# A change to a kernel

A Trainium2 kernel in Tile. Each change is traced through the code before it is run; then its result is given, and at the end why.

## The inputs

From the reference program:

~~~python
kernel_name = 'mk_gnn_resnorm_d1_gnn_160_9e9229'
def setup_inputs(seed: int = 0):
    np.random.seed(seed)
    _w = jnp.asarray
    def _rec_inputs():
        import jax
        import jax.numpy as jnp
        _gk = jax.random.key(seed)
        x = -1.686e-05 + 1 * jax.random.normal(jax.random.fold_in(_gk, 1), (50000, 160), jnp.float32)
        _s = jax.random.randint(jax.random.fold_in(_gk, 2), (800000,), 0, 50000, jnp.int32)
        _d = jax.random.randint(jax.random.fold_in(_gk, 3), (800000,), 0, 50000, jnp.int32)
        _loop = jnp.arange(50000, dtype=jnp.int32)
        src = jnp.concatenate([_s, _d, _loop])
        dst = jnp.concatenate([_d, _s, _loop])
        _o = jnp.argsort(dst, stable=True)
        src = src[_o]
        dst = dst[_o]
        edge_attr_4 = (-0.000107899 + 1.00008 * jax.random.normal(jax.random.fold_in(_gk, 11), (1650000, 4), jnp.float32))
        return x, src, dst, edge_attr_4
    x, src, dst, edge_attr_4 = _rec_inputs()
    def _L0_gnn_setup():
        import jax, jax.numpy as jnp
        import numpy as np
        N, E = (50000, 800000)
        MUL0, MUL1 = (64, 32)
        D = MUL0 + 3 * MUL1
        INV3 = float(1.0 / np.sqrt(3.0))
        INV6 = float(1.0 / np.sqrt(6.0))
        C0 = float(1.0 / np.sqrt(MUL0 + MUL1))
        C1 = float(np.sqrt(3.0 / (MUL0 + 2 * MUL1)))
        LIN_S = float(1.0 / np.sqrt(MUL0))
        LIN_V = float(1.0 / np.sqrt(MUL1))
        key = jax.random.key(seed)
        ks = jax.random.split(key, 10)
        x = jax.random.normal(ks[0], (N, D), dtype=jnp.float32)
        sh = jax.random.normal(ks[1], (E, 4), dtype=jnp.float32)
        edge_index = jax.random.randint(ks[2], (2, E), 0, N, dtype=jnp.int64)
        W1 = jax.random.normal(ks[3], (MUL0, MUL0), dtype=jnp.float32)
        W2 = jax.random.normal(ks[4], (MUL1, MUL0), dtype=jnp.float32)
        W3 = jax.random.normal(ks[5], (MUL0, MUL1), dtype=jnp.float32)
        W4 = jax.random.normal(ks[6], (MUL1, MUL1), dtype=jnp.float32)
        W5 = jax.random.normal(ks[7], (MUL1, MUL1), dtype=jnp.float32)
        Ws = jax.random.normal(ks[8], (MUL0, MUL0), dtype=jnp.float32)
        Wv = jax.random.normal(ks[9], (MUL1, MUL1), dtype=jnp.float32)
        return {'x': x, 'sh': sh, 'W1': W1, 'W2': W2, 'W3': W3, 'W4': W4, 'W5': W5, 'Ws': Ws, 'Wv': Wv, 'edge_index': edge_index}
    _L0_gnn_all = _L0_gnn_setup()
    _L0_gnn_in = {k: v for k, v in _L0_gnn_all.items() if k in ('W1', 'W2', 'W3', 'W4', 'W5', 'Ws', 'Wv', )}
    del _L0_gnn_all
    return {
        "x": x,
        "src": src,
        "dst": dst,
        "edge_attr_4": edge_attr_4,
        "L0_gnn_W1": _L0_gnn_in["W1"],
        "L0_gnn_W2": _L0_gnn_in["W2"],
        "L0_gnn_W3": _L0_gnn_in["W3"],
        "L0_gnn_W4": _L0_gnn_in["W4"],
        "L0_gnn_W5": _L0_gnn_in["W5"],
        "L0_gnn_Ws": _L0_gnn_in["Ws"],
        "L0_gnn_Wv": _L0_gnn_in["Wv"],
    }
~~~

## The kernel

This version passes the check below. Parts that the changes do not touch are left out, as marked.

~~~python
import math
from collections import deque
from contextlib import ExitStack
from functools import partial
import concourse.bass as bass
import concourse.tile as tile
from concourse import mybir
from concourse._compat import with_exitstack
from concourse.bass import ds
from concourse.masks import make_identity
F32 = mybir.dt.float32
I32 = mybir.dt.int32
BF16 = mybir.dt.bfloat16
U8 = mybir.dt.uint8
AF = mybir.ActivationFunctionType
ALU = mybir.AluOpType
AX = mybir.AxisListType
ET = mybir.EngineType
PSUM = bass.MemoryType.PSUM
LANDED = mybir.DependencyInfo(mybir.DependencyClass.Sync, mybir.DependencyReason.DATA)
P = 128
MUL0, MUL1 = 64, 32
D = MUL0 + 3 * MUL1
NK = 4
EPS = 1e-5
HALF = 0.5
# ... lines 27 to 30 left out
LIN_S = 1.0 / math.sqrt(MUL0)
LIN_V = 1.0 / math.sqrt(MUL1)
W = 32
QG = P // W
FB = P // NK
ND = D // FB
PG = 3
SG = 21
HEAD = 63
BP = 2
SB = 4
RP = 128
RS = 16
KM = 31
AHEAD = 3
SUMS = 3
def plan(n_nodes, n_edges):
    nblk = 125
    assert n_nodes % nblk == 0
    assert W == FB
    nb = n_nodes // nblk
    again = 9
    per_unit = P * n_nodes / n_edges
# ... lines 54 to 57 left out
    row = group * P + math.floor(per_unit * group * (1 - n_nodes / n_edges))
# ... lines 59 to 66 left out
def tile_gnn_resnorm(ctx: ExitStack, tc: tile.TileContext, x, src, dst, attr, W1, W2, W3, W4, W5, Ws, Wv, out, n_edges):
    nc = tc.nc
    N = x.shape[0]
    NBLK, NB, GA, G, NU, NG, L, NH, NR, FAR = plan(N, n_edges)
    EH = NH * G * P
    degree = n_edges / N
    const = ctx.enter_context(tc.tile_pool(name="const", bufs=1))
    dram = ctx.enter_context(tc.tile_pool(name="dram", bufs=1, space=bass.MemoryType.DRAM))
    ident = const.tile([P, P], F32, name="ident")
    make_identity(nc, ident)
    eps_t = const.tile([P, 1], F32, name="eps_t")
    nc.gpsimd.memset(eps_t, EPS * HALF * HALF)
    slots = const.tile([P, P], F32, name="slots")
    nc.gpsimd.iota(slots, pattern=[[1, P]], base=0, channel_multiplier=0, allow_small_or_imprecise_dtypes=True)
    BVd = dram.tile([D, NK * D], F32, name="BVd")
    BWk = const.tile([P, ND, D], F32, name="BWk")
    more = const.tile([1, 2], I32, name="more")
# ... lines 84 to 86 left out
    def weights(wp, psum):
        BS = wp.tile([MUL0, NK, D], F32, name="BS")
        BV = wp.tile([MUL1, 3, NK, D], F32, name="BV")
# ... lines 90 to 92 left out
        for name, w in (("W1", W1), ("W2", W2), ("W3", W3), ("W4", W4), ("W5", W5), ("Ws", Ws), ("Wv", Wv)):
            wsb[name] = wp.tile(list(w.shape), F32, name=name)
            nc.scalar.dma_start(wsb[name], w)
        def product(a, b):
            ra, ca = wsb[a].shape
            cb = wsb[b].shape[1]
            pt = psum.tile([ca, ra], F32, name="pt", tag="misc")
            nc.tensor.transpose(pt, wsb[a], ident[:ra, :ra])
            at = wp.tile([ca, ra], F32, name=f"{a}T")
            nc.vector.tensor_copy(at, pt)
            pp = psum.tile([ra, cb], F32, name="pp", tag="misc")
            nc.tensor.matmul(pp, at, wsb[b], start=True, stop=True)
            return pp
        def vec(rows, i):
            return rows[:, MUL0:D].rearrange("p (w i) -> p w i", i=3)[:, :, i]
# ... lines 108 to 127 left out
    def norm1(pool, ph, xt, n):
        y = pool.tile([P, D], F32, name="y")
        nc.vector.scalar_tensor_tensor(y[:n], ph, 0.0, xt, op0=ALU.max, op1=ALU.add)
        st = pool.tile([P, 6], F32, name="st")
        nc.vector.bn_stats(st[:n], y[:n])
        mv = pool.tile([P, 2], F32, name="mv")
        nc.vector.bn_aggr(mv[:n], st[:n])
        return y, mv
    def norm2(pool, mv, n):
        rstd = pool.tile([P, 1], F32, name="rstd")
        nc.scalar.activation(rstd[:n], mv[:n, 1:2], AF.Sqrt, bias=eps_t[:n])
        return rstd
    def norm3(o, y, mv, rstd, n):
        nc.vector.reciprocal(rstd[:n], rstd[:n])
        nc.vector.tensor_scalar(o[:n], y[:n], mv[:n, 0:1], rstd[:n], op0=ALU.subtract, op1=ALU.mult)
        return o
    def near(g):
        p = g * G * P
        return p / degree if p <= EH else EH / degree + (p - EH) / (degree - 1)
    nblocks = math.ceil(N / P)
    S = SB * P
# ... lines 149 to 154 left out
    NSC = math.ceil(NG / SG)
# ... lines 156 to 161 left out
    NSEG = seg_of[-1] + 1
    assert seg_of == sorted(seg_of) and set(seg_of) == set(range(NSEG)) and NSEG * S >= nblocks * P
    TW = max(h - k * S for h, k in zip(high, seg_of)) + W
    first_of = [seg_of.index(k) for k in range(NSEG)]
    last_of = [max(g for g in range(NG) if low[g] < (b + 1) * P) for b in range(nblocks)]
    with tc.tile_pool(name="once", bufs=1) as once, tc.tile_pool(name="raw", bufs=2) as rawp, \
            tc.tile_pool(name="idx", bufs=2) as idxp, tc.tile_pool(name="rows", bufs=4) as rowp, \
            tc.tile_pool(name="hots", bufs=1) as hotp, tc.tile_pool(name="ops", bufs=AHEAD + 1) as op, tc.tile_pool(name="sums", bufs=2) as sump, \
            tc.tile_pool(name="ring", bufs=2) as ringp, tc.tile_pool(name="node", bufs=6) as np_, \
            tc.tile_pool(name="ahead", bufs=6) as aheadp, \
            tc.tile_pool(name="psC", bufs=1, space=PSUM) as psC, tc.tile_pool(name="psK", bufs=1, space=PSUM) as psK, \
            tc.tile_pool(name="psP", bufs=1, space=PSUM) as psP, tc.tile_pool(name="psA", bufs=SUMS, space=PSUM) as psA, \
            tc.tile_pool(name="psM", bufs=1, space=PSUM) as psM, ExitStack() as later_pools:
        spotp, ownp = (later_pools.enter_context(tc.tile_pool(name=name, bufs=bufs))
                       for name, bufs in (("spot", 3), ("own", 2)))
        extremes = once.tile([P, 2, NSC], F32, name="extremes")
        count_ = once.tile([1, SG], F32, name="count")
        nc.gpsimd.iota(count_, pattern=[[1, SG]], base=0, channel_multiplier=0, allow_small_or_imprecise_dtypes=True)
        dev = once.tile([1, SG], F32, name="dev")
        nc.vector.memset(dev, 0.0)
        bank = psC.tile([P, 4, P], F32, name="bank")
        slotsP = bank[:, 0, :]
        nc.vector.tensor_copy(slotsP, slots)
        shareP, sumP = bank[:, 3, 64:64 + NK], bank[:, 3, 96:96 + BP * P // W]
        dq = nc.sync
        begun = []
        def load(s):
            g0 = s * SG
            ng = min(NG, g0 + SG) - g0
            u0, f0 = (g0 * G, g0) if s + 1 < NSC else ((g0 + ng) * G - P, g0 + ng - W)
            at = (g0 * G - u0, g0 - f0, ng)
            def fetch(to, what, c):
                rows = what.rearrange("(u i q) -> i u q", u=P, i=NK)
                dq.dma_start(to, rows)
            def fetch_first(to, what, c):
                firsts = what.rearrange("(g q) -> g q", g=W)[:, 0:1]
                with nc.allow_non_contiguous_dma(reason="one number of each group"):
                    dq.dma_start(to, firsts.unsqueeze(0).to_broadcast([NK, W, 1]))
            if g0 >= NH:
                C = 2 + NK
                if s * SG > NH:
                    f0 = g0 + ng - W
                    at = (at[0], g0 - f0, ng)
                p0, q0 = u0 * P - EH, f0 * G * P - EH
                r6 = rawp.tile([P, NK * W * C], F32, name="raw").rearrange("p (b e c) -> p b e c", b=NK, e=W)
                fd = rawp.tile([P, 1], F32, name="fd")
                fetch_first(fd, edges[0, q0 * C + 1:(q0 + W * G * P) * C + 1], C)
                fetch(r6.rearrange("p b e c -> p b (e c)"), edges[0, p0 * C:(p0 + P * P) * C], C)
                return s, at, None, None, fd, r6[:, :, :, 0:2].rearrange("p b e c -> p c b e"), r6[:, :, :, 2:]
            e, f = slice(u0 * P, (u0 + P) * P), slice(f0 * G * P, (f0 + W) * G * P)
            raw = rawp.tile([P, NK * W * (2 + NK)], F32, name="raw")
            ri = raw.bitcast(I32)[:, :2 * NK * W].rearrange("p (c b e) -> p c b e", c=2, b=NK)
            ra = raw[:, 2 * NK * W:].rearrange("p (b e k) -> p b e k", b=NK, e=W)
            fi = rawp.tile([P, 1], I32, name="fi")
            fetch(ri[:, 0], src1[e].rearrange("e o -> (e o)"), 1)
            fetch(ri[:, 1], dst1[e].rearrange("e o -> (e o)"), 1)
            fetch_first(fi, dst1[f].rearrange("e o -> (e o)"), 1)
            fetch(ra.rearrange("p b e k -> p b (e k)"), attr[e].rearrange("e k -> (e k)"), NK)
            return s, at, ri, fi, None, None, ra
        def cast(loaded):
            s, at, ri, fi, fd, ef, af = loaded
            if ri is not None:
                ef = rawp.tile([P, 2, NK, W], F32, name="rf")
                fd = rawp.tile([P, 1], F32, name="ff")
                if s == 0:
                    nc.vector.tensor_copy(ef[:, 0], ri[:, 0])
                nc.scalar.copy(fd, fi)
                begun.append(nc.scalar.copy(ef[:, 1:], ri[:, 1:]) if s == 0 else nc.scalar.copy(ef, ri))
            return s, at, fd, ef, af
        sources = [once.tile([P, P], I32, name=f"sources{i}") for i in range(2)]
        def clip_sources(s, n, us):
            si = sources[s % 2]
            begun.append(nc.vector.tensor_scalar(si[:, :n], bank[:, 1, us], 0.0, float(N - 1), op0=ALU.max, op1=ALU.min))
            tc.declare_no_dep(begun[-1].ins, group=f"gathered{s % 2}", reason="VectorE has turned the sums of their rows")
            return si
        def turned(a, b):
            return bank[:, 1 + a:1 + b, :].rearrange("p c (l b) -> p c b l", b=NK)
        spot_of, spots_of, ring = {}, {}, {}
        def aim(s, ng, baseB):
# ... lines 241 to 243 left out
            center = idxp.tile([1, SG], I32, name="center")
            nc.vector.tensor_scalar(center, count_, each, near(g0) + (gs.start - g0) * each, op0=ALU.mult, op1=ALU.add)
            to = idxp.tile([1, SG], F32, name="to")
            nc.vector.scalar_tensor_tensor(to[:, :ng], center[:, :ng], float(-off), baseB[0:1, :ng], op0=ALU.add, op1=ALU.max)
            nc.vector.scalar_tensor_tensor(to[:, :ng], center[:, :ng], float(off), to[:, :ng], op0=ALU.add, op1=ALU.min)
            off_ = idxp.tile([1, SG], F32, name="off_")
            nc.vector.tensor_tensor(off_[:, :ng], baseB[0:1, :ng], to[:, :ng], op=ALU.not_equal)
            nc.vector.tensor_tensor(dev[:, :ng], dev[:, :ng], off_[:, :ng], op=ALU.add)
            spot = spotp.tile([1, SG], I32, name="spot")
# ... lines 253 to 257 left out
        def find(g):
            if g not in spot_of:
                s, u = g // SG, g % SG
                n = min(math.ceil(SG / 2), SG - u, NG - g)
                _, v = nc.values_load_multi_w_load_instructions(
                    spots_of[s][0:1, u:u + n], engines=[ET.DVE], min_val=0, max_val=TW - W,
                    skip_runtime_bounds_check_because="held within bounds")
                for i in range(n):
                    k = seg_of[g + i]
                    spot_of[g + i] = nc.s_assert_within(v[i], low[g + i] - k * S, high[g + i] - k * S,
                                                        skip_runtime_bounds_check_because="held within bounds")
            return spot_of.pop(g)
        def place(cast_):
# ... lines 271 to 277 left out
            baseB = idxp.tile([P, W], F32, name="baseB")
# ... lines 279 to 286 left out
            pk = psK.tile([P, NK, P], F32, name="pk")
# ... lines 288 to 291 left out
            rel = idxp.tile([P, P], F32, name="rel")
# ... lines 293 to 299 left out
        def gather(s, placed, u, n):
            xg = rowp.tile([P, PG * G, D], F32, name="xg")
            for j in range(n):
                tc.add_to_no_dep_group(f"gathered{s % 2}", nc.gpsimd.indirect_dma_start(
                    out=xg[:, j, :], out_offset=None, in_=x,
                    in_offset=bass.IndirectOffsetOnAxis(ap=placed[0][:, u + j:u + j + 1], axis=0)).ins)
            return [xg[:, j, :] for j in range(n)]
        def spread(placed, u, n):
            si, rel, pk = placed
            hot = hotp.tile([P, PG * G, W], F32, name="hot")
            nc.vector.tensor_tensor(hot[:, :n], slotsP[:, 0:W].unsqueeze(1).to_broadcast([P, n, W]),
                                    rel[:, u:u + n].unsqueeze(2).to_broadcast([P, n, W]), op=ALU.is_equal)
            ha = op.tile([P, PG * G, NK, W], F32, name="ha")
            nc.vector.tensor_tensor(ha[:, :n], hot[:, :n].unsqueeze(2).to_broadcast([P, n, NK, W]),
                                    pk[:, :, u:u + n].rearrange("p k u -> p u k").unsqueeze(3)
                                    .to_broadcast([P, n, NK, W]), op=ALU.mult)
            return ha
        written = {"misc": [], "ps": []}
        def fresh(kind):
            written[kind].append([])
        def wrote(kind, ins):
            ws = written[kind]
            for old in ws[-1 - SUMS] if kind == "ps" and len(ws) > SUMS else []:
                tc.declare_no_dep(ins.ins, old, reason="its reader has waited for it")
            ws[-1].append(ins.ins)
            return ins
        def group_sums(p, rows, ha):
            ps = psA.tile([P, PG, D], F32, name="ps")
            fresh("ps")
            for j, xr in enumerate(rows):
                mm = nc.tensor.matmul(ps[:, j // G, :], ha[:, j].rearrange("p k w -> p (k w)"), xr,
                                      start=j % G == 0, stop=j % G == G - 1)
                if j % G == 0:
                    wrote("ps", mm)
                else:
                    written["ps"][-1].append(mm.ins)
                yield ps
        def turn_sums(p, ps):
            s, g, ng = pairs[p]
            at = sump.tile([P, PG, ND, W], F32, name="sums")
# ... lines 340 to 350 left out
        C = 2 + NK
        npacks = math.ceil(NR / RP)
        real = math.ceil((n_edges - EH) / L)
        LW = math.ceil(L / W) * W
        def row_start(r):
            lo, hi = (math.floor(r * L * (1 - 1 / degree)) - 2 * FAR - 2, math.ceil(r * L * (1 - 1 / degree)) + 2 * FAR + 2)
            return (max(lo, 0), hi if r else 0), (max(math.floor((EH + r * L) / degree) - FAR - 2, 0),
                                                  math.ceil((EH + r * L) / degree) + FAR + 2)
        edges = dram.tile([1, (row_start(NR - 1)[0][1] + L) * C], F32, name="edges")
        selves = dram.tile([1, (row_start(NR - 1)[1][1] + W) * NK], F32, name="selves")
# ... lines 361 to 363 left out
        def row_table(tmp):
            raw = tmp.tile([npacks, RP + 1], I32, name="raw")
            at = tmp.tile([npacks, RP + 1], F32, name="at")
            node = tmp.tile([npacks, RP + 1], F32, name="node")
            whole = tmp.tile([npacks, RP + 1], I32, name="whole")
# ... lines 369 to 377 left out
            zeros = tmp.tile([P, nz * NK], F32, name="zeros")
# ... lines 379 to 401 left out
        def pack(c):
# ... lines 403 to 407 left out
            def read():
                T["pri"] = pri = packp.tile([P, 2, L + 1], I32, name="pri")
                T["pra"] = pra = packp.tile([P, LW, NK], F32, name="pra")
                dq.dma_start(pri[:n, 0, :L], src1[e].rearrange("(r e) o -> r (e o)", e=L))
                dq.dma_start(pri[:n, 1, :L], dst1[e].rearrange("(r e) o -> r (e o)", e=L))
                dq.dma_start(pri[:n, 1, L:], dst1[e0 + L:e0 + L + n * L].rearrange("(r e) o -> r (e o)", e=L)[:, 0:1])
                dq.dma_start(pra[:n, :L].rearrange("r e k -> r (e k)"), attr[e].rearrange("(r e) k -> r (e k)", e=L))
            def begin():
                T["prow"] = rows = packp.tile([P, L + 1, C], F32, name="prow")
# ... lines 417 to 419 left out
                T["marks"] = psP.tile([P, 1024], F32, name="marks")
                T["cum"] = packp.tile([P, L + 1], F32, name="cum")
                T["hit"] = packp.tile([P, L], F32, name="hit")
                T["mine"] = packp.tile([P, W, NK], F32, name="mine")
# ... lines 424 to 428 left out
            def count(h, a, e):
                rows, m, cum, hit = T["prow"], T["marks"][:n], T["cum"], T["hit"][:, a:e]
                q = slice(0, e - a)
                nc.scalar.copy(m[:, q], T["pri"][:n, 0, a:e])
                nc.vector.tensor_tensor(hit[:n, q], m[:, q], rows[:n, a:e, 1], op=ALU.is_equal)
                nc.vector.tensor_tensor(m[:, q], m[:, q], rows[:n, a + 1:e + 1, 1], op=ALU.not_equal)
                nc.vector.tensor_tensor(m[:, q], m[:, q], hit[:n, q], op=ALU.mult)
                nc.vector.tensor_tensor_scan(cum[:n, a + 1:e + 1], m[:, q], limit[:n].to_broadcast([n, e - a]),
                                             cum[:n, a:a + 1], op0=ALU.add, op1=ALU.min)
            def mark(h, a, e):
                rows, m, cum, far = T["prow"], T["marks"][:n], T["cum"], T["far"]
                q = slice(0, e - a)
                nc.vector.scalar_tensor_tensor(m[:, q], cum[:n, a:e], float(KM), m[:, q], op0=ALU.is_lt, op1=ALU.mult)
                nc.vector.scalar_tensor_tensor(far[:n, a:e], m[:, q], 0.0, cum[:n, a + 1:e + 1],
                                               op0=ALU.is_equal, op1=ALU.mult)
                nc.vector.tensor_tensor(m[:, q], m[:, q], cum[:n, a + 1:e + 1], op=ALU.mult)
            def examine(h, a, e):
                rows, m, wk = T["prow"], T["marks"][:n], T["hit"][:, a:e]
                q = slice(0, e - a)
                col = slice(c, c + 1)
                nc.vector.scalar_tensor_tensor(wk[:n, q], rows[:n, a:e, 1], rows[:n, 0, 1:2], m[:, q],
                                               op0=ALU.subtract, op1=ALU.subtract)
                nc.vector.scalar_tensor_tensor(wk[:n, q], wk[:n, q], 1.0, m[:, q], op0=ALU.add, op1=ALU.mult)
                nc.vector.tensor_reduce(packed[:n, 0, col], wk[:n, q], axis=AX.X, op=ALU.min)
                nc.vector.tensor_reduce(packed[:n, 1, col], wk[:n, q], axis=AX.X, op=ALU.max)
            def aim(h, a, e):
                m, to = T["marks"][:n], T["hit"].bitcast(I32)[:n, a:e]
                q = slice(0, e - a)
                nc.vector.tensor_tensor(to, place_[:n, a:e], m[:, q], op=ALU.subtract)
                nc.vector.tensor_scalar(to, to, W - 1, W, op0=ALU.bitwise_and, op1=ALU.bitwise_or)
                nc.vector.scalar_tensor_tensor(to, m[:, q], 0.0, to, op0=ALU.is_gt, op1=ALU.mult)
            for h, (a, e_) in enumerate(halves):
                steps += [partial(f, h, a, e_) for f in (count, mark, examine, aim)]
            def close():
                rows, cum = T["prow"], T["cum"]
                nc.vector.scalar_tensor_tensor(counts[:n, 0, c:c + 1], cum[:n, L:L + 1], rows[:n, 0, 1:2], rows[:n, L, 1:2],
                                               op0=ALU.add, op1=ALU.subtract)
                f = max(0, min(n, real - 1 - r0))
                if f:
                    nc.vector.tensor_copy(counts[:f, 1, c:c + 1], cum[:f, L:L + 1])
# ... lines 469 to 487 left out
            def moves(far, what, all_):
                bits = KM.bit_length()
                for b in range(bits):
                    yield from shift(b, T[far].bitcast(I32), T[what], b == bits - 1 and not all_)
            def pick(a, e):
                m = T["marks"][:n, 0:e - a]
                nc.vector.tensor_scalar(m, T["hit"].bitcast(I32)[:n, a:e], float(W), None, op0=ALU.is_equal)
                pra = T["pra"][:n, a:e]
                nc.vector.tensor_tensor(pra, pra, m.unsqueeze(2).to_broadcast([n, e - a, NK]), op=ALU.mult)
            def collect():
                nc.vector.tensor_reduce(T["mine"][:n], T["pra"][:n].rearrange("p (m w) k -> p w k m", w=W),
                                        axis=AX.X, op=ALU.add)
# ... lines 500 to 526 left out
            def put(mem, at, what):
                size = 4 * what.shape[1] * what.shape[2]
                dq.dma_start(mem[ds(at, size)].rearrange("(o f) -> o f", o=1),
                             what.bitcast(U8).rearrange("p e c -> p (e c)"))
            def stored():
                rows_stored[0] = r0 + n
            for head, j in [(False, j) for j in range(RS)] + [(True, 0)]:
                steps.append(partial(store, head, j))
            return steps + [stored]
        def rows_of(b):
            nb = min(P, N - b * P)
            return nb, slice(b * P, b * P + nb)
        def together(b):
            bs = list(range(b // BP * BP, min(nblocks, b // BP * BP + BP)))
            return bs if all(rows_of(i)[0] == P for i in bs) else [b]
        def ahead(bs):
            nb = rows_of(bs[0])[0]
            n0, n1 = rows_of(bs[0])[1].start, rows_of(bs[-1])[1].stop
            xt = aheadp.tile([P, BP, D], F32, name="xt")
            dq.dma_start(xt[:nb, :len(bs)], x[n0:n1, :].rearrange("(h n) d -> n h d", h=len(bs)))
            mv = np_.tile([P, BP, 2], F32, name="mv")
            return [(xt, mv, h) for h in range(len(bs))]
        def begin_segment(k):
            ring[k] = ringp.tile([P, ND, TW], F32, name="ring")
            own = own_blocks(k)
            end = min((own[-1][-1] + 1) * P, nblocks * P) - k * S if own else 0
            (nc.vector if k else nc.gpsimd).memset(ring[k][:, :, end:], 0.0)
        def own_blocks(k):
            if min((k + 1) * S, N) <= row_start(0)[1][0]:
                return []
            return [list(range(b, min(b + BP, nblocks))) for b in range(k * SB, min((k + 1) * SB, nblocks), BP)]
        def ask_own(k, bs, got):
            n0, n1 = rows_of(bs[0])[1].start, rows_of(bs[-1])[1].stop
            assert rows_stored[0] == NR or row_start(rows_stored[0])[1][0] >= n1
            n = n1 - n0
            nq = next(q for q in range(math.ceil(n / W), n + 1) if n % q == 0)
            m = n // nq
            assert nq <= BP * P // W
            xr = ownp.tile([P, BP * P // W, D], F32, name="xr")
            sa = ownp.tile([P, BP * P // W, NK], F32, name="sa")
            got.extend((xr, sa, nq))
            mine = x[n0:n1, :].rearrange("(w q) d -> w (q d)", q=nq)
            shares = selves[0, n0 * NK:n1 * NK].rearrange("(w f) -> w f", w=m)
            if m == W:
                dq.dma_start(xr[:, :nq].rearrange("p q d -> p (q d)"), mine.unsqueeze(0).to_broadcast([NK, W, nq * D]))
                dq.dma_start(sa[:, :nq].rearrange("p q k -> p (q k)"),
                             shares.unsqueeze(0).to_broadcast([NK, W, nq * NK]))
                return
            nc.vector.memset(xr[:, :nq], 0.0)
            nc.vector.memset(sa[:, :nq], 0.0)
            for part in range(NK):
                r = slice(part * W, part * W + m)
                dq.dma_start(xr[r, :nq].rearrange("p q d -> p (q d)"), mine)
                dq.dma_start(sa[r, :nq].rearrange("p q k -> p (q k)"), shares)
        def set_own(k, bs, got):
            xr, sa, nq = got
            nc.vector.tensor_tensor(sa[:, :nq], sa[:, :nq], shareP.unsqueeze(1).to_broadcast([P, nq, NK]), op=ALU.mult)
            nc.vector.tensor_reduce(sumP[:, :nq], sa[:, :nq], axis=AX.X, op=ALU.add)
            nc.vector.tensor_tensor(xr[:, :nq], xr[:, :nq], sumP[:, :nq].unsqueeze(2).to_broadcast([P, nq, D]), op=ALU.mult)
            c0 = bs[0] * P - k * S
            c1 = (bs[-1] + 1) * P - k * S
            assert c0 + nq * W <= TW
            nc.vector.transpose(ring[k][:, :, c0:c0 + nq * W].rearrange("p b (w q) -> p q b w", q=nq),
                                xr[:, :nq].rearrange("p q (b f) -> p q b f", f=FB))
            if c0 + nq * W < c1:
                nc.vector.memset(ring[k][:, :, c0 + nq * W:c1], 0.0)
        products = {}
        def block(b, xt, mv, h):
            nb, row = rows_of(b)
            k, c0 = b // SB, b % SB * P
            bs = together(b)
            if b == bs[0]:
                products[b] = psM.tile([P, BP, D], F32, name="phb", tag="misc")
                fresh("misc")
            ph = products[bs[0]]
            for i in range(ND):
                wrote("misc", nc.tensor.matmul(ph[:nb, h], ring[k][:, i, c0:c0 + nb], BWk[:, i, :],
                                               start=i == 0, stop=i == ND - 1))
                yield 1
            if b != bs[-1]:
                return
            n = len(bs)
            y = xt[:nb, :n]
            nc.vector.scalar_tensor_tensor(y, ph[:nb, :n], 0.0, y, op0=ALU.max, op1=ALU.add)
            st = np_.tile([P, BP, 6], F32, name="st")
            for i in range(n):
                nc.vector.bn_stats(st[:nb, i], y[:, i])
            for i in range(n):
                nc.vector.bn_aggr(mv[:nb, i], st[:nb, i])
        pairs = [(s, g, min(PG, NG - g, (s + 1) * SG - g)) for s in range(NSC)
                 for g in range(s * SG, min(NG, (s + 1) * SG), PG)]
        ones = once.tile([P, P], F32, name="ones")
        nc.vector.memset(ones, 1.0)
# ... lines 620 to 625 left out
        for _ in placing:
            pass
        first_ones = [begun[0].ins, begun[1].ins, begun[-2].ins, begun[-1].ins]
        strayed = once.tile([P, 2], F32, name="strayed")
        nc.vector.memset(strayed, 0.0)
        spots = once.tile([npacks, 2 * RP], I32, name="spots")
        limit = once.tile([P, 1], F32, name="limit")
        nc.vector.memset(limit, float(KM))
        quarter = once.tile([P, NK], F32, name="quarter")
        of_k = once.tile([P, NK], F32, name="of_k")
        nc.gpsimd.iota(quarter, pattern=[[-W, NK]], base=0, channel_multiplier=1, allow_small_or_imprecise_dtypes=True)
        nc.vector.tensor_scalar(of_k, quarter, 0.0, None, op0=ALU.is_ge)
        nc.vector.scalar_tensor_tensor(shareP, quarter, float(W), of_k, op0=ALU.is_lt, op1=ALU.mult)
        none = once.tile([P, 1], I32, name="none")
        nc.vector.memset(none, 0)
        packed = once.tile([P, 2, npacks], F32, name="packed")
        counts = once.tile([P, 2, npacks], F32, name="counts")
# ... lines 643 to 645 left out
        place_ = once.tile([P, L], F32, name="place")
        nc.gpsimd.iota(place_, pattern=[[1, L]], base=1, channel_multiplier=0, allow_small_or_imprecise_dtypes=True)
        later = {}
        tasks, credit = deque(), [0.0]
        def after_pair(p, f, *args):
            later.setdefault(p, []).append((f, args))
        def hand_over(p):
            for f, args in later.pop(p, []):
                tasks.append((f, args))
        def work(more_):
            credit[0] = min(credit[0] + more_, more_)
            while tasks and credit[0] > 0:
                if isinstance(tasks[0], tuple):
                    f, args = tasks[0]
                    tasks[0] = f(*args) or iter(())
                cost = next(tasks[0], None)
                if cost is None:
                    tasks.popleft()
                else:
                    credit[0] -= cost
        of_nodes, rstds = {}, {}
        def do_ahead(b):
            bs = together(b)
            if b == bs[0]:
                of_nodes.update(zip(bs, ahead(bs)))
        def do_block(b):
            yield from block(b, *of_nodes[b])
        def do_root(b):
            bs = together(b)
            if b == bs[-1]:
                n, (_, mv, _) = rows_of(b)[0], of_nodes[b]
                rstds[b] = np_.tile([P, BP], F32, name="rstd")
                nc.scalar.activation(rstds[b][:n, :len(bs)], mv[:n, :len(bs), 1], AF.Sqrt, bias=eps_t[:n])
        def do_store(b):
            bs = together(b)
            if b == bs[-1]:
                n, rstd = rows_of(b)[0], rstds.pop(b)
                nc.vector.reciprocal(rstd[:n, :len(bs)], rstd[:n, :len(bs)])
                for i in bs:
                    xt, mv, h = of_nodes[i]
                    nc.vector.tensor_scalar(xt[:n, h], xt[:n, h], mv[:n, h, 0:1], rstd[:n, h:h + 1],
                                            op0=ALU.subtract, op1=ALU.mult)
        def do_send(b):
            bs = together(b)
            if b == bs[-1]:
                n0, n1 = rows_of(bs[0])[1].start, rows_of(b)[1].stop
                xt = of_nodes[b][0]
                dq.dma_start(out[n0:n1, :].rearrange("(h n) d -> n h d", h=len(bs)), xt[:rows_of(b)[0], :len(bs)])
                for i in bs:
                    of_nodes.pop(i)
        def do_cast(s):
            raws[s] = cast(raws[s])
        def do_place(s):
            yield from place(raws.pop(s))
        def flag(i, most):
            return nc.values_load(more[0:1, i:i + 1], min_val=0, max_val=most,
                                  skip_runtime_bounds_check_because="0 or the number of passes")
        def examine_all():
            checks = ((extremes[:, 0], ALU.min, 0.0, ALU.is_lt), (extremes[:, 1], ALU.max, W - 1.0, ALU.is_gt),
# ... lines 705 to 709 left out
            worst = once.tile([P, len(checks)], F32, name="worst")
            wrong = once.tile([P, len(checks)], F32, name="wrong")
# ... lines 712 to 716 left out
            bad = once.tile([P, 1], F32, name="bad")
# ... lines 718 to 722 left out
        def read_flags():
            flags.extend((flag(0, 1), flag(1, NB)))
        START = 2
        raws, has, flags = {}, {}, []
        def spread_pair(p):
            if p < len(pairs):
                s, g, ng = pairs[p]
                has[p] = spread(placed[s], (g - s * SG) * G, ng * G)
        for p in range(AHEAD):
            spread_pair(p)
        per = SG // PG
        def reach(s):
            end = min(NG, (s + 1) * SG) * G * P
            if s * SG < NH:
                return 0
            if s + 1 < NSC:
                end = max(end, (s * SG * G + P) * P)
            if s * SG == NH:
                end = max(end, (s * SG + W) * G * P)
            return end - EH
        packs, due = [], []
        for i in range(npacks):
            first = next(s for s in range(NH // SG, NSC)
                         if reach(s) > row_start(i * RP)[0][0])
            own = next((k for k in range(NSEG) if min((k + 1) * S, N) > row_start(i * RP)[1][0] and own_blocks(k)), NSEG - 1)
            due.append(min((first - 1) * per - 1, first_of[own] // PG - 5))
            packs.append(pack(i))
        done, began = 0, START
        behind_sources.close()
        for k in range(1, NSEG):
            p = first_of[k] // PG
            after_pair(max(p - 2, START), begin_segment, k)
            for bs in own_blocks(k):
                got = []
                after_pair(p - 5, ask_own, k, bs, got)
                after_pair(p - 2, set_own, k, bs, got)
        for b, g in enumerate(last_of):
            p = g // PG
            after_pair(max(p - 2, START - 1), do_ahead, b)
            for d, f in ((1, do_block), (2, do_root), (3, do_store), (4, do_send)):
                after_pair(p + d, f, b)
        later_pools.enter_context(tc.manual_schedule(engines={ET.SP, ET.PE, ET.DVE, ET.Activation}))
        turning = None
        for p, (s, g, ng) in enumerate(pairs):
            if p % per == 0 and s + 1 < NSC:
                end = reach(s + 1)
                assert end <= 0 or rows_stored[0] == NR or end <= row_start(rows_stored[0])[0][0]
                raws[s + 1] = load(s + 1)
                after_pair(p + 1, do_cast, s + 1)
                if s + 2 == NSC:
                    after_pair(p + 4, examine_all)
                    after_pair(p + 6, read_flags)
            rows = gather(s, placed[s], (g - s * SG) * G, ng * G)
            for j, ps in enumerate(group_sums(p, rows, has.pop(p))):
                if j == 1 and turning:
                    turn_sums(*turning)
                    turning = None
                if j == 3:
                    spread_pair(p + AHEAD)
                    if (p + AHEAD) % per == per - 1 and s + 1 < NSC:
                        for _ in do_place(s + 1):
                            pass
                work(1.0)
                if packs and p >= START:
                    when = p + (j + 1) / (ng * G)
                    todo = math.ceil(len(packs[0]) * min(1, (when - began) / max(1, due[0] - began)))
# ... lines 789 to 796 left out
            if p == START - 2:
                with ExitStack() as behind, tc.tile_pool(name="begin", bufs=1) as beginp:
# ... lines 799 to 801 left out
            if p == START - 1:
                with ExitStack() as behind, tc.tile_pool(name="table", bufs=1) as tablep:
# ... lines 804 to 806 left out
                packp = later_pools.enter_context(tc.tile_pool(name="pack", bufs=1))
# ... lines 808 to 813 left out
    JU = NU // P
    mm_d = dram.tile([2, NU], F32, name="mm_d")
    tab_d = dram.tile([2, NB], I32, name="tab_d")
    tab = const.tile([1, 2, NB], I32, name="tab")
    CB = math.ceil(NB / P)
    while NB % CB:
        CB += 1
    PB = NB // CB
    SEG = JU * max(s for s in range(1, 17) if P % s == 0)
    once_more, blocks = flags
    general = ctx.enter_context(tc.tile_pool(name="general", bufs=1))
    base = general.tile([P, NB], F32, name="base")
    BWh = general.tile([D // 2, 2, NK, D], F32, name="BWh")
    with tc.tile_pool(name="up", bufs=1) as up, tc.tile_pool(name="us", bufs=2) as us, tc.For_i(0, once_more, 1):
        nc.scalar.dma_start(BWh.rearrange("p h k o -> p h (k o)"), BVd.rearrange("(h p) o -> p h o", h=2))
        nc.gpsimd.iota(base, pattern=[[NBLK, NB]], base=0, channel_multiplier=0, allow_small_or_imprecise_dtypes=True)
        dall = up.tile([P, JU, P], I32, name="dall")
        mm = up.tile([P, 2, JU], F32, name="mm")
# ... lines 832 to 835 left out
        lob = up.tile([PB, CB], F32, name="lob")
        hib = up.tile([PB, CB], F32, name="hib")
# ... lines 838 to 842 left out
        far = up.tile([PB, 2, CB, nseg], F32, name="far2")
        for s in range(nseg):
            seg = us.tile([PB, 2, SEG], F32, name="seg")
            nc.sync.dma_start(seg, mm_d[:, s * SEG:(s + 1) * SEG].unsqueeze(0).to_broadcast([PB, 2, SEG]))
            num = us.tile([PB, 2, SEG], F32, name="num")
# ... lines 848 to 851 left out
            for c in range(CB):
                hit = us.tile([PB, SEG], F32, name="hit")
                nc.vector.tensor_scalar(hit, seg[:, 1], lob[:, c:c + 1], None, op0=ALU.is_ge)
                nc.vector.scalar_tensor_tensor(hit, seg[:, 0], hib[:, c:c + 1], hit, op0=ALU.is_lt, op1=ALU.mult)
                at = us.tile([PB, 2, SEG], F32, name="at")
                nc.vector.tensor_mul(at, num, hit.unsqueeze(1).to_broadcast([PB, 2, SEG]))
                nc.vector.tensor_reduce(far[:, :, c, s], at, axis=AX.X, op=ALU.max)
        ends = up.tile([PB, 2, CB], F32, name="ends")
        nc.vector.tensor_reduce(ends, far, axis=AX.X, op=ALU.max)
        f = up.tile([PB, CB], F32, name="f")
        nc.vector.tensor_scalar(f, ends[:, 0], -1.0, float(NU), op0=ALU.mult, op1=ALU.add)
        nc.vector.tensor_tensor(f, f, ends[:, 1], op=ALU.min)
        ti = up.tile([PB, 2, CB], I32, name="ti")
# ... lines 865 to 867 left out
        nc.sync.dma_start(tab, tab_d.unsqueeze(0))
    def table(row, b):
        return nc.values_load(tab[0:1, row, ds(b, 1)], engines=mybir.ALL_ENGINES, min_val=0, max_val=NU - GA + 1,
                              skip_runtime_bounds_check_because="computed here, as a number of units")
    with tc.tile_pool(name="edges2", bufs=2) as ep, tc.tile_pool(name="ops2", bufs=2) as op, \
            tc.tile_pool(name="node2", bufs=1) as np_, tc.tile_pool(name="psA2", bufs=2, space=PSUM) as psA, \
            tc.tile_pool(name="psF2", bufs=1, space=PSUM) as psF:
        with tc.For_i(0, blocks, 1) as b:
            u0 = table(0, b)
            u1 = table(1, b)
            acc = np_.tile([NBLK, NK, D], F32, name="acc")
            nc.vector.memset(acc, 0.0)
            with tc.For_i(u0, u1, GA) as u:
                u = nc.s_assert_within(u, 0, NU - GA, skip_runtime_bounds_check_because="below u1")
                s_t = ep.tile([P, GA], I32, name="s_t")
                d_t = ep.tile([P, GA], I32, name="d_t")
                a_t = ep.tile([P, GA, NK], F32, name="a_t")
# ... lines 885 to 888 left out
                rel = ep.tile([P, GA], F32, name="rel2")
                nc.vector.tensor_scalar(rel, d_t, base[:, ds(b, 1)], None, op0=ALU.subtract)
                xg = op.tile([P, GA, D], F32, name="xg2")
# ... lines 892 to 895 left out
                hot = op.tile([P, GA, NBLK], F32, name="hotb")
                nc.vector.tensor_tensor(hot, slots[:, :NBLK].unsqueeze(1).to_broadcast([P, GA, NBLK]),
                                        rel.unsqueeze(2).to_broadcast([P, GA, NBLK]), op=ALU.is_equal)
                xa = op.tile([P, GA, NK, D], F32, name="xa")
                nc.vector.tensor_mul(xa, xg.unsqueeze(2).to_broadcast([P, GA, NK, D]),
                                     a_t.unsqueeze(3).to_broadcast([P, GA, NK, D]))
                ps = psA.tile([NBLK, 2, 512], F32, name="ps2")
# ... lines 903 to 909 left out
            for h in range(2):
                pt = psF.tile([D // 2, NK, P], F32, name="pt2")
                for k in range(NK):
                    nc.tensor.transpose(pt[:, k, :NBLK], acc[:, k, h * (D // 2):(h + 1) * (D // 2)], ident[:NBLK, :NBLK])
                at = np_.tile([D // 2, NK, NBLK], F32, name=f"ac{h}")
                nc.scalar.copy(at, pt[:, :, :NBLK])
                parts.append(at)
            ph = psF.tile([NBLK, D], F32, name="ph2")
# ... lines 918 to 923 left out
            xt = np_.tile([NBLK, D], F32, name="xt2")
            nc.scalar.dma_start(xt, x[row, :])
            y, mv = norm1(np_, ph, xt, NBLK)
            o = np_.tile([P, D], F32, name="o")
            norm3(o, y, mv, norm2(np_, mv, NBLK), NBLK)
            nc.scalar.dma_start(out[row, :], o[:NBLK])
_WEIGHTS = ["L0_gnn_W1", "L0_gnn_W2", "L0_gnn_W3", "L0_gnn_W4", "L0_gnn_W5", "L0_gnn_Ws", "L0_gnn_Wv"]
def kernel(**inputs):
# ... lines 932 to 947 left out
    args = [nc.dram_tensor(name, a.shape, mybir.dt.from_np(a.dtype), kind="ExternalInput").ap()
            for name, a in arrays.items()]
    out = nc.dram_tensor("out_0", x.shape, F32, kind="ExternalOutput").ap()
# ... lines 951 to 955 left out
~~~

## The check

Each version is built for the chip and then run in the instruction-level simulator with its race detector on. The run must end, and the outputs must be finite and agree with the reference within bounds. A version can fail by a data race, a semaphore race, a deadlock, NaN or inf, wrong values, a read of memory that it has not written, or a refusal by the build. The simulator fills memory that was never written with NaN and refuses most reads of bytes that still belong to an earlier tile. Tile gives a tile its slot at its first write; tiles of one tag take their slots in the order in which the code first writes them, while other ready work may be reordered; a deadlock over slots is found when the kernel is built.

## Change 1, to the kernel above

~~~diff
--- before.py
+++ after.py
@@ -37,7 +37,9 @@
 PG = 3
 SG = 21
 HEAD = 63
-BP = 2
+BP = 4
+AT = 2
+REST = 8
 SB = 4
 RP = 128
 RS = 16
@@ -168,12 +170,12 @@
             tc.tile_pool(name="idx", bufs=2) as idxp, tc.tile_pool(name="rows", bufs=4) as rowp, \
             tc.tile_pool(name="hots", bufs=1) as hotp, tc.tile_pool(name="ops", bufs=AHEAD + 1) as op, tc.tile_pool(name="sums", bufs=2) as sump, \
             tc.tile_pool(name="ring", bufs=2) as ringp, tc.tile_pool(name="node", bufs=6) as np_, \
-            tc.tile_pool(name="ahead", bufs=6) as aheadp, \
+            tc.tile_pool(name="ahead", bufs=3) as aheadp, \
             tc.tile_pool(name="psC", bufs=1, space=PSUM) as psC, tc.tile_pool(name="psK", bufs=1, space=PSUM) as psK, \
             tc.tile_pool(name="psP", bufs=1, space=PSUM) as psP, tc.tile_pool(name="psA", bufs=SUMS, space=PSUM) as psA, \
             tc.tile_pool(name="psM", bufs=1, space=PSUM) as psM, ExitStack() as later_pools:
         spotp, ownp = (later_pools.enter_context(tc.tile_pool(name=name, bufs=bufs))
-                       for name, bufs in (("spot", 3), ("own", 2)))
+                       for name, bufs in (("spot", 3), ("own", 1)))
         extremes = once.tile([P, 2, NSC], F32, name="extremes")
         count_ = once.tile([1, SG], F32, name="count")
         nc.gpsimd.iota(count_, pattern=[[1, SG]], base=0, channel_multiplier=0, allow_small_or_imprecise_dtypes=True)
@@ -182,7 +184,7 @@
         bank = psC.tile([P, 4, P], F32, name="bank")
         slotsP = bank[:, 0, :]
         nc.vector.tensor_copy(slotsP, slots)
-        shareP, sumP = bank[:, 3, 64:64 + NK], bank[:, 3, 96:96 + BP * P // W]
+        shareP, sumP = bank[:, 3, 64:64 + NK], bank[:, 3, 96:96 + SB * P // W]
         dq = nc.sync
         begun = []
         def load(s):
@@ -543,9 +545,9 @@
             nb = rows_of(bs[0])[0]
             n0, n1 = rows_of(bs[0])[1].start, rows_of(bs[-1])[1].stop
             xt = aheadp.tile([P, BP, D], F32, name="xt")
-            dq.dma_start(xt[:nb, :len(bs)], x[n0:n1, :].rearrange("(h n) d -> n h d", h=len(bs)))
+            dq.dma_start(xt[:nb, :len(bs)], x[n0:n1, :].rearrange("(n h) d -> n h d", h=len(bs)))
             mv = np_.tile([P, BP, 2], F32, name="mv")
-            return [(xt, mv, h) for h in range(len(bs))]
+            return xt, mv
         def begin_segment(k):
             ring[k] = ringp.tile([P, ND, TW], F32, name="ring")
             own = own_blocks(k)
@@ -554,16 +556,16 @@
         def own_blocks(k):
             if min((k + 1) * S, N) <= row_start(0)[1][0]:
                 return []
-            return [list(range(b, min(b + BP, nblocks))) for b in range(k * SB, min((k + 1) * SB, nblocks), BP)]
+            return [list(range(k * SB, min((k + 1) * SB, nblocks)))]
         def ask_own(k, bs, got):
             n0, n1 = rows_of(bs[0])[1].start, rows_of(bs[-1])[1].stop
             assert rows_stored[0] == NR or row_start(rows_stored[0])[1][0] >= n1
             n = n1 - n0
             nq = next(q for q in range(math.ceil(n / W), n + 1) if n % q == 0)
             m = n // nq
-            assert nq <= BP * P // W
-            xr = ownp.tile([P, BP * P // W, D], F32, name="xr")
-            sa = ownp.tile([P, BP * P // W, NK], F32, name="sa")
+            assert nq <= SB * P // W
+            xr = ownp.tile([P, SB * P // W, D], F32, name="xr")
+            sa = ownp.tile([P, SB * P // W, NK], F32, name="sa")
             got.extend((xr, sa, nq))
             mine = x[n0:n1, :].rearrange("(w q) d -> w (q d)", q=nq)
             shares = selves[0, n0 * NK:n1 * NK].rearrange("(w f) -> w f", w=m)
@@ -590,29 +592,28 @@
                                 xr[:, :nq].rearrange("p q (b f) -> p q b f", f=FB))
             if c0 + nq * W < c1:
                 nc.vector.memset(ring[k][:, :, c0 + nq * W:c1], 0.0)
-        products = {}
-        def block(b, xt, mv, h):
-            nb, row = rows_of(b)
-            k, c0 = b // SB, b % SB * P
-            bs = together(b)
-            if b == bs[0]:
-                products[b] = psM.tile([P, BP, D], F32, name="phb", tag="misc")
+        def block(bs, xt, mv):
+            nb = rows_of(bs[0])[0]
+            n, k, c0 = len(bs), bs[0] // SB, bs[0] % SB * P
+            assert n == 1 or c0 + n * nb <= S
+            st = np_.tile([P, BP, 6], F32, name="st")
+            for h0 in range(0, n, AT):
+                hs = range(h0, min(n, h0 + AT))
+                ph = psM.tile([P, AT, D], F32, name="phb", tag="misc")
                 fresh("misc")
-            ph = products[bs[0]]
-            for i in range(ND):
-                wrote("misc", nc.tensor.matmul(ph[:nb, h], ring[k][:, i, c0:c0 + nb], BWk[:, i, :],
-                                               start=i == 0, stop=i == ND - 1))
-                yield 1
-            if b != bs[-1]:
-                return
-            n = len(bs)
-            y = xt[:nb, :n]
-            nc.vector.scalar_tensor_tensor(y, ph[:nb, :n], 0.0, y, op0=ALU.max, op1=ALU.add)
-            st = np_.tile([P, BP, 6], F32, name="st")
-            for i in range(n):
-                nc.vector.bn_stats(st[:nb, i], y[:, i])
-            for i in range(n):
-                nc.vector.bn_aggr(mv[:nb, i], st[:nb, i])
+                for h in hs:
+                    for i in range(ND):
+                        nodes = ring[k][:, i, c0:c0 + n * nb].rearrange("p (c h) -> p h c", h=n)[:, h]
+                        wrote("misc", nc.tensor.matmul(ph[:nb, h - h0], nodes, BWk[:, i, :], start=i == 0, stop=i == ND - 1))
+                        yield 1
+                y = xt[:nb, hs.start:hs.stop]
+                nc.vector.scalar_tensor_tensor(y, ph[:nb, :len(hs)], 0.0, y, op0=ALU.max, op1=ALU.add)
+                for h in hs:
+                    nc.vector.bn_stats(st[:nb, h], xt[:nb, h])
+                for h in hs:
+                    nc.vector.bn_aggr(mv[:nb, h], st[:nb, h])
+                for _ in range(REST if hs.stop < n else 0):
+                    yield 1
         pairs = [(s, g, min(PG, NG - g, (s + 1) * SG - g)) for s in range(NSC)
                  for g in range(s * SG, min(NG, (s + 1) * SG), PG)]
         ones = once.tile([P, P], F32, name="ones")
@@ -664,35 +665,24 @@
                 else:
                     credit[0] -= cost
         of_nodes, rstds = {}, {}
-        def do_ahead(b):
-            bs = together(b)
-            if b == bs[0]:
-                of_nodes.update(zip(bs, ahead(bs)))
-        def do_block(b):
-            yield from block(b, *of_nodes[b])
-        def do_root(b):
-            bs = together(b)
-            if b == bs[-1]:
-                n, (_, mv, _) = rows_of(b)[0], of_nodes[b]
-                rstds[b] = np_.tile([P, BP], F32, name="rstd")
-                nc.scalar.activation(rstds[b][:n, :len(bs)], mv[:n, :len(bs), 1], AF.Sqrt, bias=eps_t[:n])
-        def do_store(b):
-            bs = together(b)
-            if b == bs[-1]:
-                n, rstd = rows_of(b)[0], rstds.pop(b)
-                nc.vector.reciprocal(rstd[:n, :len(bs)], rstd[:n, :len(bs)])
-                for i in bs:
-                    xt, mv, h = of_nodes[i]
-                    nc.vector.tensor_scalar(xt[:n, h], xt[:n, h], mv[:n, h, 0:1], rstd[:n, h:h + 1],
-                                            op0=ALU.subtract, op1=ALU.mult)
-        def do_send(b):
-            bs = together(b)
-            if b == bs[-1]:
-                n0, n1 = rows_of(bs[0])[1].start, rows_of(b)[1].stop
-                xt = of_nodes[b][0]
-                dq.dma_start(out[n0:n1, :].rearrange("(h n) d -> n h d", h=len(bs)), xt[:rows_of(b)[0], :len(bs)])
-                for i in bs:
-                    of_nodes.pop(i)
+        def do_ahead(bs):
+            of_nodes[bs[0]] = ahead(bs)
+        def do_block(bs):
+            yield from block(bs, *of_nodes[bs[0]])
+        def do_root(bs):
+            n, (_, mv) = rows_of(bs[0])[0], of_nodes[bs[0]]
+            rstds[bs[0]] = np_.tile([P, BP], F32, name="rstd")
+            nc.scalar.activation(rstds[bs[0]][:n, :len(bs)], mv[:n, :len(bs), 1], AF.Sqrt, bias=eps_t[:n])
+        def do_store(bs):
+            n, rstd, (xt, mv) = rows_of(bs[0])[0], rstds.pop(bs[0]), of_nodes[bs[0]]
+            nc.vector.reciprocal(rstd[:n, :len(bs)], rstd[:n, :len(bs)])
+            for h in range(len(bs)):
+                nc.vector.tensor_scalar(xt[:n, h], xt[:n, h], mv[:n, h, 0:1], rstd[:n, h:h + 1],
+                                        op0=ALU.subtract, op1=ALU.mult)
+        def do_send(bs):
+            n0, n1 = rows_of(bs[0])[1].start, rows_of(bs[-1])[1].stop
+            xt, _ = of_nodes.pop(bs[0])
+            dq.dma_start(out[n0:n1, :].rearrange("(n h) d -> n h d", h=len(bs)), xt[:rows_of(bs[0])[0], :len(bs)])
         def do_cast(s):
             raws[s] = cast(raws[s])
         def do_place(s):
@@ -757,10 +747,11 @@
                 after_pair(p - 5, ask_own, k, bs, got)
                 after_pair(p - 2, set_own, k, bs, got)
         for b, g in enumerate(last_of):
-            p = g // PG
-            after_pair(max(p - 2, START - 1), do_ahead, b)
-            for d, f in ((1, do_block), (2, do_root), (3, do_store), (4, do_send)):
-                after_pair(p + d, f, b)
+            bs, p = together(b), g // PG
+            if b == bs[-1]:
+                after_pair(max(p - 2, START - 1), do_ahead, bs)
+                for d, f in ((1, do_block), (3, do_root), (4, do_store), (5, do_send)):
+                    after_pair(p + d, f, bs)
         later_pools.enter_context(tc.manual_schedule(engines={ET.SP, ET.PE, ET.DVE, ET.Activation}))
         turning = None
         for p, (s, g, ng) in enumerate(pairs):
@@ -768,10 +759,11 @@
                 end = reach(s + 1)
                 assert end <= 0 or rows_stored[0] == NR or end <= row_start(rows_stored[0])[0][0]
                 raws[s + 1] = load(s + 1)
-                after_pair(p + 1, do_cast, s + 1)
                 if s + 2 == NSC:
                     after_pair(p + 4, examine_all)
                     after_pair(p + 6, read_flags)
+            if p % per == 2 and s + 1 < NSC:
+                do_cast(s + 1)
             rows = gather(s, placed[s], (g - s * SG) * G, ng * G)
             for j, ps in enumerate(group_sums(p, rows, has.pop(p))):
                 if j == 1 and turning:
~~~

### Trace

1. The diff, hunk by hunk.
- Constants: `BP` goes from 2 to 4; `AT = 2` and `REST = 8` are new.
- Pools: `ahead` goes from 6 to 3 slots, `own` from 2 to 1.
- `sumP` becomes `bank[:, 3, 96:96 + SB * P // W]`, columns 96 to 112 in PSUM.
- `ahead`: the x rows map as `(n h)`, so partition n holds consecutive rows; it returns `xt, mv`.
- `own_blocks`/`ask_own`: one list per segment, with `xr` and `sa` sized by SB.
- `block`: runs per list of blocks, two products per PSUM tile `phb` (tag misc), strided columns of `ring[k]`, with idle yields.
- `do_*`: take a list `bs`; the send uses `(n h)`.
- Schedule of blocks: one set of tasks per list, at offsets -2, 1, 3, 4, 5.
- Cast: direct `do_cast(s + 1)` at `p % per == 2`.

2. Own rows, full segment: n = 512, so nq = 16, m = 32 = W and `nq <= 16` holds. The transpose writes columns 0 to 512, w stepping by 16, which matches `(w q)` in `mine`. Last segment, k = 97: blocks 388 to 390, n = 50000 - 49664 = 336; q from 11 gives 12, m = 28, and 12 * 32 = 384 = c1. Rows of partitions 28 to 31 of each part come from the memsets. Values agree. `sumP[:, :nq]` needs 16 columns and has 16, up to 112 of 128; other users of `bank[:, 3]` may lie in left-out lines. Each VectorE instruction here takes at most one tensor input from PSUM, which the Trainium skill's PSUM page allows.

3. Does one `own` slot block? G itself is left out with plan, but a chunk of SG = 21 groups is fetched as P = 128 units, and 21 * 6 = 126 fits while 21 * 7 does not, so G is at most 6, and 6 is what fills the fetch. A pair is then 3 * 6 * 128 = 2304 edges, and past the head there are 32 edges per node, so 72 nodes. A segment of 512 nodes takes about 7 pairs. `set_own(k)` is queued at p - 2 and `ask_own(k + 1)` at about p + 7 - 5 = p + 2. The reader of the old slot comes first in the FIFO `tasks`, so the slot frees.

4. Is the node order the same for input, product and output? Full list: column `c*4 + h` of `ring[k]` goes to partition c of slice h, and x and out place row n0 + 4c + h there. A list of one has h = 1 and is the identity; block 390 has nb = 80 and column range 256 to 336. The assertion `c0 + n * nb <= S` gives 512 <= 512. `phb` is 2 * 160 * 4 = 1280 bytes, inside one 2 KiB bank, and each accumulation group finishes before the next starts in that bank. `start` of the next group clears bits only, not data. That closes the arithmetic.

5. Cast: the load is at `p % 7 == 0`, the cast at 2, and place at the pair with `(p + 3) % 7 == 6`, so 3. `raws[s + 1]` exists and is cast before place pops it. Closed.

6. Ring: the whole list is read at its last block's p + 1, the moment the last block was read before; begin_segment(k + 2) comes about 7 pairs after begin_segment(k + 1), with the FIFO keeping the block's matmuls ahead of it. `mv`, `st` and `rstd` have six slots and far fewer live at a time.

7. The `ahead` pool with 3 slots. A tile `xt` is first written by the DMA in `ahead`, issued from `dq = nc.sync`. Its last reader is the DMA in `do_send`, also from `nc.sync`. Thus it lives from task offset -2 to +5. In the middle, lists are one per segment, about 7 pairs apart, lifetime 7 pairs: at most two or so are live, and three slots serve.

8. The end of the graph. `nblocks` = ceil(50000 / 128) = 391. `together(388)` builds [388, 389, 390]; `rows_of(390)` gives 80 rows, so `all(...)` is false and the function returns `[b]`. So 388, 389 and 390 are three separate lists, each taking a whole `xt` of 4 * 160 floats. Call B = [384..387], then c = [388], d = [389], e = [390].

9. Can e get a slot in time? At the first write of e's `xt`, tiles B, c and d have all taken slots, in code order. With three slots, e needs B to have been released (c and d are sent later than B). B's release needs `do_send(B)`, queued at pB + 5. `do_ahead(e)` is queued at pe - 2. So the code needs pe - pB >= 7; at equality, registration order puts B's send first.

10. The distance pe - pB. pB is the pair of the last group with `low[g] < 388 * 128` = 49664; pe is the pair of the last group with `low[g] < 391 * 128`. The remaining nodes are 50000 - 49664 = 336, at 72 per pair: 4.7 pairs. The lines that fill `low` are left out; if it lies below `near(g)` by a margin, as a lower bound would, pB moves later and the distance shrinks. With G = 5 it would be 336 / 60 = 5.6, still under 7. A padded group or two past the last edge adds less than one pair. So pe - pB is about 3 to 6, and `do_ahead(e)` enters `tasks` before `do_send(B)`.

11. Could the scheduler put the send first? `tc.manual_schedule(engines={ET.SP, ...})` covers SP, so SP's instructions keep the code's order. The load of e stands ahead of the store of B on SP, and it waits for the slot that this store must release. Nothing later on SP can issue. The store of B cannot move to another queue: `do_send` issues it from `dq`. The cycle is closed by a single engine's order.

12. Did the old pool avoid this? Old lists at the end were [384,385], [386,387], [388,389], [390] with six slots and a lifetime of 6 pairs at 3.6 pairs spacing; two or three live at once. Six covered it. Halving the slots while splitting the tail into three singles is what removes the room.

13. Checks of A = [380..383] for d: send(A) is at pA + 5, about pB - 2; ahead(d) is at pd - 2, with pd no earlier than pB, and on ties A's send is registered first. So c and d pass; e is the first to fail.

14. Weighing: the values, shapes and PSUM use trace through. The tail of `ahead` is a slot cycle on SP that depends only on static task order, so it is expected when the kernel is built. The residual doubt is the left-out `plan`, which fixes G and the exact pair numbers. The forecast is a deadlock over the slots of `xt`.

Verdict before the run: it deadlocks (chance of passing: 14 in 100).

### Result

The version deadlocked.

~~~text
DeadlockException: Deadlock detected!
Tile xt_85308 (needed by I-85309, InstDMACopy from kernel.py::548) is waiting for a slot of tag 'xt' (without tag= or offset=, a tile's tag is its name) of pool 'ahead' (bufs=3); all of that tag's slots are held by xt_84840, xt_85058, xt_85291.
If the tiles on a line above must be live at the same time, raise bufs= for their tag or give some of them another tag.
  line 943, in kernel: with tile.TileContext(nc) as tc:
~~~

## Trying a fix

Steps 8 to 11 found it: three holders of `xt`, likely lists B, c and d, block the load of e, `xt_85308` in pool `ahead` (bufs=3). Each load must follow the send three lists earlier; ordering it needs no fourth slot in SBUF.

~~~diff
--- before.py
+++ after.py
@@ -747,10 +747,13 @@
                 after_pair(p - 5, ask_own, k, bs, got)
                 after_pair(p - 2, set_own, k, bs, got)
+        sent_at = []
         for b, g in enumerate(last_of):
             bs, p = together(b), g // PG
             if b == bs[-1]:
-                after_pair(max(p - 2, START - 1), do_ahead, bs)
+                ahead_at = max([p - 2, START - 1] + sent_at[-3:-2])
+                after_pair(ahead_at, do_ahead, bs)
                 for d, f in ((1, do_block), (3, do_root), (4, do_store), (5, do_send)):
-                    after_pair(p + d, f, bs)
+                    after_pair(max(p + d, ahead_at), f, bs)
+                sent_at.append(max(p + 5, ahead_at))
         later_pools.enter_context(tc.manual_schedule(engines={ET.SP, ET.PE, ET.DVE, ET.Activation}))
         turning = None
~~~

The load of a fourth list is now queued no earlier than the send that frees its slot; at equal pairs registration order puts the send first. No task moves past the last pair number already used, and no space is added. Full lists keep their times. The risk is a fault the build hid: left-out users of `bank`, a race in the moved casts, or the strided product operands. Chance of passing: 77 in 100.

The patched version passed the check.

The run confirms that ordering each load behind the send three lists earlier ends the slot cycle, with `bufs=3` kept; the patched version was not run on a chip. The patch cures the fault for the check. It gives up the early load of the last list, which is now queued only after that send. "Full lists keep their times" rests on the left-out `plan` and `low`. A fourth slot of 2560 bytes per partition is another place, untested for space.

## Why change 1 failed

A tile waits for a slot held by earlier tiles of its tag: the message and the description of the check say so. That `tc.manual_schedule` keeps SP in code order is read from its name and arguments, since the page prints no definition of it. Before the change, six slots for lists of at most two blocks covered the same tail.

On a chip. The build stops while the instructions are being ordered, so no program exists and nothing reaches a chip.

The trace in hindsight. Steps 8 to 11 decided it, and the run bears them out on the pool and the tag; the message does not name the blocks of the holders.

Step 12 is wrong in one number: it gives the old tiles a lifetime of 6 pairs, but the old `do_ahead` acted on the first block of a list and the old `do_send` on its last, so a full list of two lived about 6 + 128 / 72, or 7.8 pairs, which six slots still covered.

Steps 3, 6, 7, 10, 12 and 13 rest on G, whose value `plan` leaves out: 6 was a guess from 21 * 6 = 126 <= 128. Step 10 also rests on the left-out filling of `low`. The deadlock agrees with a distance under 7 pairs at the tail, but the exact pair numbers remain unprinted. The patched version does not depend on them: it takes the later of the planned pair and the pair of the send three lists earlier.

To carry over. When a change cuts a pool's slots because tiles now cover more blocks, count the live tiles at the ragged tail, where the grouping falls back to single blocks, against the tasks between first write and last read on an engine kept in code order.
